# A change to a kernel

A Trainium2 kernel in Tile for eight cores. Each change is traced through the code before it is run; then its result is given, and at the end why.

## The inputs

From the reference program:

~~~python
kernel_name = 'mk_adaln_d1_jaxref_r8_4649f5'
~~~

The reference program's inputs, by name, type and shape, before any split over the cores:

~~~text
L0_attn_x: bfloat16 [4, 512, 256]
L0_attn_attn_norm_w: bfloat16 [256]
L0_attn_ffn_norm_w: bfloat16 [256]
L0_attn_w_qkv: bfloat16 [768, 256]
L0_attn_w_o: bfloat16 [256, 256]
L0_attn_w_up: bfloat16 [1024, 256]
L0_attn_w_down: bfloat16 [256, 512]
L0_ffn_Wg: bfloat16 [704, 256]
L0_ffn_Wu: bfloat16 [704, 256]
L0_ffn_Wd: bfloat16 [256, 704]
L0_ffn_Wr: bfloat16 [8, 256]
L0_ffn_Ag: bfloat16 [8, 16, 256]
L0_ffn_Bg: bfloat16 [8, 704, 16]
L0_ffn_Au: bfloat16 [8, 16, 256]
L0_ffn_Bu: bfloat16 [8, 704, 16]
L0_ffn_Ad: bfloat16 [8, 16, 704]
L0_ffn_Bd: bfloat16 [8, 256, 16]
L0_c: bfloat16 [4, 256]
L0_wmod: bfloat16 [256, 1536]
~~~

## The kernel

This version passes the check below. Parts that the changes do not touch are left out, as marked.

~~~python
import ml_dtypes
import numpy as np
from concourse import mybir
from concourse.libnrt import PhysicalAddress, get_dma_mask_from_physical, logical_to_physical_core_id
BF = mybir.dt.bfloat16
F32 = mybir.dt.float32
F16 = mybir.dt.float16
ALU = mybir.AluOpType
ACT = mybir.ActivationFunctionType
AX = mybir.AxisListType
NEG = -1.0e30
EPS = 1e-5
def input_shard_spec():
    all8 = ("core_a", "core_b", "hbm")
    return {
        "L0_attn_w_o": (all8, None),
        "L0_attn_w_up": (all8, None),
        "L0_attn_w_down": (all8, None),
        "L0_ffn_Wg": (all8, None),
        "L0_ffn_Wu": (all8, None),
        "L0_ffn_Wd": (all8, None),
        "L0_ffn_Ag": (all8, None, None),
# ... lines 23 to 30 left out
def _consts():
# ... lines 32 to 44 left out
    sin = np.sin(ang) * np.where(half == 1, 1.0, -1.0)[:, None]
    pm = ((p[:, None] // 8) % 4 == np.arange(4)[None, :]).astype(np.float64)
    iota = np.tile(np.repeat(np.arange(8.0), 16), (128, 1))
    bfc = np.concatenate([ident, perm, tri, i32, pm, ones] + lm + [iota], 1).astype(ml_dtypes.bfloat16)
    return bfc, np.concatenate([cos, sin], 1).astype(np.float32)
def kernel(tc, ins, outs):
    nc = tc.nc
    V, S, G, T = nc.vector, nc.scalar, nc.gpsimd, nc.tensor
# ... lines 53 to 62 left out
    ):
        def wt(name, shape, dt=BF):
            return W.tile(shape, dt, name=name)
        def at(name, shape, dt=BF):
            return A.tile(shape, dt, name=name)
        held = []
        def pbank(i, dt=F32):
            return P.tile([128, 512 if dt == F32 else 1024], dt, name="p%d" % i, bufs=1)
        def bank(dt=F32):
            return pbank(held.pop(0), dt)
        D = nc.sync.dma_start
# ... lines 74 to 90 left out
        def shard(name, key, n, d, src=None):
            t = wt(name, [n, d])
            D(out=t[:], in_=ins[key][:, :] if src is None else src)
            return t
# ... lines 95 to 120 left out
        idh = wt("idh", [128, 128], F16)
        nwf = wt("nwf", [128, 2], F32)
        TS = [slice(0, 128), slice(128, 256)]
        h = at("h", [128, 2, 256], F32)
# ... lines 125 to 128 left out
        xh = at("xh", [128, 2, 256], F16)
        sq = at("sq", [128, 2, 256])
        rq = at("rq", [128, 2], F32)
        dq = at("dq", [128, 2, 128], F16)
        qks = at("qks", [128, 4, 256], F32)
        modrow = at("modrow", [128, 512], F32)
        W_WO, W_UP, W_DN, W_G, W_U, W_WD, W_AG, W_AU, W_AD, W_BG, W_BU, W_BD, W_N = 0, 64, 320, 448, 624, 800, 992, 1024, 1056, 1152, 1240, 1328, 1360
        FO = [0, 128, 256, 384, 512, 576]
# ... lines 137 to 139 left out
        def allw(o, n, p=slice(0, 128), r=slice(0, 8)):
            return allA[p, r, o:o + n] if o < W_WD else allB[p, r, o - W_WD:o - W_WD + n]
        def tr(pt, o, src):
            T.transpose(pt[0:src.shape[1], o:o + src.shape[0]], src, ident[0:src.shape[0], 0:src.shape[0]])
# ... lines 144 to 150 left out
        bz5 = at("bz5", [128, 2, 128])
        pm = wt("pm", [128, 4], F32)
        hm = wt("hm", [128, 4, 128], F16)
        i32x = wt("i32x", [128, 32, 16])
        zero = wt("zero", [128, 512])
        mhalf = wt("mhalf", [128, 1], F32)
# ... lines 157 to 161 left out
        GR = [slice(32 * g, 32 * g + 32) for g in range(4)]
        nm = at("nm", [128, 2, 2, 4, 4])
        dg = at("dg", [128, 2, 2, 32, 16])
        pTs = [A.tile([128, 32, 128], F16, name="pT%d" % b) for b in range(2)]
        ctxT = at("ctxT", [128, 2, 256], F16)
        x2 = at("x2", [128, 2, 256], F32)
        x2T = at("x2T", [128, 2, 256], F16)
        g2 = at("g2", [128, 512], F32)
        gmg = at("gmg", [128, 512], F32)
        modc = at("modc", [128, 4], F32)
        def wmov(o, n=32):
            return allw(o, n)
        def upw(f, kc):
            return allA[:, f, W_UP + 128 * kc:W_UP + 128 * kc + 128]
        def warm(n, rhs=None, i=6):
            pw = pbank(i)
            for _ in range(n):
                T.matmul(pw[:], lhsT=zero[:, 0:128] if rhs is None else idh[:], rhs=zero[:] if rhs is None else rhs, start=True, stop=True)
        def qk_project(c):
            pa = bank()
            for w, o in ((wqk, 0), (rotT, 256)):
                for kc in (1, 0):
                    T.matmul(pa[:, o:o + 256], lhsT=w[:, c % 2, kc, c // 2], rhs=hT[:, kc], start=kc == 1, stop=kc == 0)
            return pa
        more, F = {}, {}
        def scale(c):
            V.tensor_tensor(qkT[:, c], qks[:, c], more["prq"][:, 0:256], ALU.mult)
        def mask(c, b, E):
            src = qkT[:, c, TS[b]]
            if E is not S:
                E.tensor_tensor(mqk[:, c, b], src.unsqueeze(1).to_broadcast([128, 4, 128]), hm[:], ALU.mult)
            for j in range(4 if E is S else 0):
                S.activation(mqk[:, c, b, j], src, ACT.Copy, scale=pm[:, j:j + 1])
        def pass1(dst, b, c, ch):
            n = 32 * ch + 32
            for ps in GR:
                T.matmul(dst[ps], lhsT=qkT[ps, c, b * 128 + 32 * ch:b * 128 + 32 * ch + 32], rhs=mqk[ps, 2 + c, b, :, 0:n], start=True, stop=False, skip_group_check=True)
            d4 = dst.rearrange("p (j k) -> p j k", j=4)
            for ps in GR:
                T.matmul(d4[ps, :, n - 32:n], lhsT=ident[ps, ps], rhs=tri[ps].unsqueeze(1).to_broadcast([32, 4, 32]), start=False, stop=True, skip_group_check=True)
        smax = {}
        def scores1(b, c, part):
            x = bank()
            if part == 3:
                pass1(x[:], b, c, 3)
                smax[b, c, 3] = x[:]
            elif part == 2:
                pass1(x[:, 0:384], b, c, 2)
                pass1(x[:, 384:512], b, c, 0)
                smax[b, c, 2], smax[b, c, 0] = x[:, 0:384], x[:, 384:512]
            else:
                pass1(x[:, 0:256], b, c, 1)
                smax[b, c, 1] = x[:, 0:256]
        def rmax(b, c, ch):
            V.tensor_reduce(nm[:, b, c, :, ch], smax[b, c, ch].rearrange("p (j k) -> p j k", k=32 * ch + 32), AX.X, ALU.max, negate=True)
        def diag(b, c):
            V.tensor_tensor(dg[:, b, c], nm[:, b, c].rearrange("p j h -> p (j h)").unsqueeze(1).to_broadcast([128, 32, 16]), i32x[:], ALU.mult)
        def scores2(b, c):
            s2 = smax[b, c] = [bank() for _ in range(4)]
            for g, ps in enumerate(GR):
                T.matmul(s2[g][:], lhsT=ones[ps], rhs=dg[ps, b, c].rearrange("p q (j h) -> p j h q", j=4), start=True, stop=False, skip_group_check=True)
            for ch in range(4):
                for g, ps in enumerate(GR):
                    T.matmul(s2[g][:].rearrange("p (j h q) -> p j h q", j=4, h=4)[:, :, ch], lhsT=cbf[ps, 452 + 128 * ch:580 + 128 * ch],
                             rhs=i32[ps].unsqueeze(1).to_broadcast([32, 4, 32]), start=False, stop=False, skip_group_check=True)
            for g, ps in enumerate(GR):
                T.matmul(s2[g][:], lhsT=qkT[ps, 2 + c, TS[b]], rhs=mqk[ps, c, b], start=False, stop=True, skip_group_check=True)
        def exps(b, c, g):
            h0 = c * 16 + g * 4
            S.activation(pTs[b][:, h0:h0 + 4].rearrange("p a k -> p (a k)"), smax[b, c][g][:], ACT.Exp, scale=8 ** -0.5)
        def context_mm(b, c, cx):
            for hh in range(16 * c, 16 * c + 16):
                T.matmul(cx[:, hh * 9:hh * 9 + 9], lhsT=pTs[b][:, hh], rhs=v9[:, b, hh], start=True, stop=True)
        gab = at("gab", [128, 512], F32)
        gsg = at("gsg", [128, 512], F32)
# ... lines 237 to 241 left out
        ow = at("ow", [128, 2, 2, 128], F16)
        nid = at("nid", [128, 128])
        zT = at("zT", [128, 2, 2, 128], F16)
        zm = at("zm", [128, 2, 2, 2, 128])
# ... lines 246 to 254 left out
        def gate(j):
            s = slice(256 * j, 256 * j + 256)
            V.tensor_scalar(gsg[:, s], g2[:, s], 0.0, 0.5, ALU.is_ge, ALU.subtract)
            yield
            V.scalar_tensor_tensor(gab[:, s], gmg[:, s], 0.5, gsg[:, s], ALU.max, ALU.mult)
            yield
        class Block:
            def __init__(self, b):
                self.b, self.ts = b, TS[b]
                self.hna = at("hna%d" % b, [128, 256], F16)
                self.u8, self.v8 = self.small("u8", 8), self.small("v8", 8)
            def small(self, name, n=1, dt=F32):
                return at("%s%d" % (name, self.b), [128, n], dt)
            def cx(self, c, cx=None):
                self.cxt = getattr(self, "cxt", None)
                if self.cxt is None:
                    self.cxt = bank()
                context_mm(self.b, c, self.cxt)
            def cxa(self):
                self.cx(0)
            def cxb(self):
                self.cx(1)
            def rc(self, c=None):
                if c in (None, 0):
                    self.rcp = at("rc%d" % self.b, [128, 32, 1], F32)
                    self.cnt = at("cn%d" % self.b, [128, 256], F16)
                H = slice(0, 32) if c is None else slice(16 * c, 16 * c + 16)
                V.reciprocal(self.rcp[:, H], self.cxt[:, 0:288].rearrange("p (h d) -> p h d", d=9)[:, H, 8:9])
            def cn(self, c=None):
                H = slice(0, 32) if c is None else slice(16 * c, 16 * c + 16)
                V.tensor_tensor(self.cnt[:].rearrange("p (h d) -> p h d", d=8)[:, H], self.cxt[:, 0:288].rearrange("p (h d) -> p h d", d=9)[:, H, 0:8],
                                self.rcp[:, H].to_broadcast([128, H.stop - H.start, 8]), ALU.mult)
            def transposed(self, src, pt):
                for kc in range(2):
                    T.transpose(pt[:, kc * 128:kc * 128 + 128], src[:, kc * 128:kc * 128 + 128], idh[:])
                return pt
            def Tc(self, c=None):
                if c is None:
                    self.ptc = self.transposed(self.cnt, bank(F16))
                else:
                    if c == 0:
                        self.ptc = bank(F16)
                    T.transpose(self.ptc[:, c * 128:c * 128 + 128], self.cnt[:, c * 128:c * 128 + 128], idh[:])
            def ct(self, c=None):
                k = slice(0, 2) if c is None else slice(c, c + 1)
                V.tensor_copy(ctxT[:, k, self.ts], self.ptc[:, 0:256].rearrange("p (k t) -> p k t", k=2)[:, k])
            def wo(self, c=None):
                if c in (None, 0):
                    self.po = bank()
                for kc in range(2) if c is None else (c,):
                    T.matmul(self.po[:, 0:256], lhsT=ctxT[:, kc, self.ts], rhs=wmov(W_WO + 32 * kc), start=kc == 0, stop=kc == 1)
            def rc0(self):
                self.rc(0)
            def rc1(self):
                self.rc(1)
            def cn0(self):
                self.cn(0)
            def cn1(self):
                self.cn(1)
            def Tc0(self):
                self.Tc(0)
            def Tc1(self):
                self.Tc(1)
            def ct0(self):
                self.ct(0)
            def ct1(self):
                self.ct(1)
            def wo0(self):
                self.wo(0)
            def wo1(self):
                self.wo(1)
            def x2(self):
                V.tensor_tensor(x2[:, self.b], h[:, self.b], self.po[:, 0:256], ALU.add)
            def sq(self):
                junk = R.tile([128, 256], BF, name="junk")
                self.msq = self.small("msq")
                V.tensor_tensor_reduce(junk[:], x2[:, self.b], x2[:, self.b], 1.0 / 256, EPS, ALU.mult, ALU.add, self.msq[:])
            def pw(self):
                self.rs = self.small("par")
                G.tensor_tensor(self.rs[:], self.msq[:], mhalf[:], ALU.pow)
            def hn(self):
                V.tensor_scalar(self.hna[:], x2[:, self.b], self.rs[:], None, ALU.mult)
            def T(self):
                self.pt = self.transposed(self.hna, bank(F16))
            def xT0(self):
                V.tensor_scalar(x2T[:, 0, self.ts], self.pt[:, 0:128], nwf[:, 0:1], None, ALU.mult)
            def xT1(self):
                V.tensor_scalar(x2T[:, 1, self.ts], self.pt[:, 128:256], nwf[:, 1:2], None, ALU.mult)
            def xS0(self):
                S.activation(x2T[:, 0, self.ts], self.pt[:, 0:128], ACT.Copy, scale=nwf[:, 0:1])
            def xS1(self):
                S.activation(x2T[:, 1, self.ts], self.pt[:, 128:256], ACT.Copy, scale=nwf[:, 1:2])
            def ha(self):
                S.activation(self.hna[:], x2[:, self.b], ACT.Copy, scale=self.rs[:])
            def Ga(self):
                G.tensor_tensor(xg[:, self.b], x2[:, self.b], ga, ALU.mult)
            def Gb(self):
                G.tensor_tensor(xg[:, self.b], xg[:, self.b], x_sb[:, self.b], ALU.add)
            def U(self, f):
                pg = bank()
                for o, fo in ((0, f), (128, 4 + f)):
                    for kc in range(2):
                        T.matmul(pg[:, o:o + 128], lhsT=upw(fo, kc), rhs=x2T[:, kc, self.ts], start=kc == 0, stop=kc == 1)
                self.up = getattr(self, "up", {})
                self.up[f] = R.tile([128, 128], F32, name="slu", bufs=16), pg
            def u(self, f):
                sg, pg = self.up[f]
                S.activation(sg[:], pg[:, 0:128], ACT.Silu)
            def a(self, f):
                sg, pg = self.up[f]
                V.scalar_tensor_tensor(aT[:, f, self.ts], sg[:], 2.0 ** -6, pg[:, 128:256], ALU.mult, ALU.mult)
            def W(self):
                self.pd = bank()
                for f in range(4):
                    T.matmul(self.pd[:, 0:256], lhsT=aT[:, f, self.ts], rhs=dng[:, f] if self.b else wmov(W_DN + 32 * f), start=f == 0, stop=f == 3)
            def t(self):
                self.t3 = at("t3%d" % self.b, [128, 256], F32)
                V.scalar_tensor_tensor(self.t3[:], self.pd[:, 0:256], 64.0, ga, ALU.mult, ALU.mult)
            def x(self):
                if self.b:
                    V.scalar_tensor_tensor(x3[:, self.b], self.pd[:, 0:256], 64.0, xg[:, self.b], ALU.mult, ALU.add)
                else:
                    V.tensor_tensor(x3[:, self.b], self.t3[:], xg[:, self.b], ALU.add)
            def n(self):
                self.st = self.small("st2", 6)
                V.bn_stats(self.st[:], x3[:, self.b])
            def g(self):
                self.mv = self.small("mv2", 2)
                V.bn_aggr(self.mv[:], self.st[:])
            def p(self):
                ve, self.rs = self.small("pbv"), self.small("pbr")
                V.tensor_scalar(ve[:], self.mv[:, 1:2], EPS, None, ALU.add)
                G.tensor_tensor(self.rs[:], ve[:], mhalf[:], ALU.pow)
            def h(self):
                self.hnt = at("hnb%d" % self.b, [128, 256], F16)
                V.tensor_scalar(self.hnt[:], x3[:, self.b], self.mv[:, 0:1], self.rs[:], ALU.subtract, ALU.mult)
            def E0(self):
                self.Ev(0)
            def E1(self):
                self.Ev(1)
            def F0(self):
                self.Ea(0)
            def F1(self):
                self.Ea(1)
            def Ev(self, kc):
                V.tensor_scalar(h2T[:, kc, self.ts], self.pth[:, kc * 128:kc * 128 + 128], modc[:, 2 + kc:3 + kc], modc[:, kc:kc + 1], ALU.mult, ALU.add)
            def Ea(self, kc):
                S.activation(h2T[:, kc, self.ts], self.pth[:, kc * 128:kc * 128 + 128], ACT.Identity, scale=modc[:, 2 + kc:3 + kc], bias=modc[:, kc:kc + 1])
            def L(self):
                self.pl = bank()
                for kc in range(2):
                    T.matmul(self.pl[:, 0:8], lhsT=h2T[:, kc, self.ts], rhs=arT[:, kc, 256:264], start=kc == 0, stop=kc == 1)
            def Z(self):
                self.pz = pz = bank()
                for i in range(2):
                    for kc in range(2):
                        T.matmul(pz[:, i * 128:i * 128 + 128], lhsT=arT[:, kc, i * 128:i * 128 + 128], rhs=h2T[:, kc, self.ts], start=kc == 0, stop=kc == 1)
            def zc(self):
                S.copy(zT[:, self.b].rearrange("p a b -> p (a b)"), self.pz[:, 0:256])
            def m(self):
                self.m8 = self.small("m8", 8)
                V.max(self.m8[:], self.pl[:, 0:8])
            def i(self):
                self.ix = self.small("ix", 8, mybir.dt.uint32)
                V.max_index(self.ix[:], self.m8[:], self.pl[:, 0:8])
            def f(self):
                self.ixf = self.small("ixf", 8)
                V.tensor_copy(self.ixf[:], self.ix[:])
            def o(self):
                V.tensor_scalar(oh[:, self.b, 0], iota, self.ixf[:, 0:1], None, ALU.is_equal)
            def o1(self):
                V.tensor_scalar(oh[:, self.b, 1], iota, self.ixf[:, 1:2], None, ALU.is_equal)
            def P(self):
                self.pm1 = bank()
                T.matmul(self.pm1[:, 0:128], lhsT=oh[:, self.b, 0], rhs=ident, start=True, stop=True)
                T.matmul(self.pm1[:, 128:256], lhsT=oh[:, self.b, 1], rhs=ident, start=True, stop=False)
                T.matmul(self.pm1[:, 128:256], lhsT=oh[:, self.b, 0], rhs=nid[:], start=False, stop=True)
            def expand(self, E, src, k):
                E.tensor_tensor(zm[:, self.b, :, k], src.unsqueeze(1).to_broadcast([128, 2, 128]), zT[:, self.b], ALU.mult)
            def z0(self):
                self.expand(V, self.pm1[:, 0:128], 0)
            def z1(self):
                self.expand(V, self.pm1[:, 128:256], 1)
            def zs(self):
                self.pmk = at("pmk%d" % self.b, [128, 128])
                S.copy(self.pmk[:], self.pm1[:, 128:256])
            def zp(self):
                self.expand(G, self.pmk[:], 1)
            def ra(self):
                self.d8 = self.small("d8", 8)
                V.tensor_scalar(self.d8[:], self.m8[:], self.m8[:, 0:1], None, ALU.subtract)
            def rt(self):
                self.t8 = self.small("t8", 8)
                S.activation(self.t8[:], self.d8[:], ACT.Tanh, scale=0.5)
            def rb(self):
                V.tensor_scalar(self.u8[:], self.t8[:], -1.0, 1.0, ALU.mult, ALU.add)
            def rv(self):
                V.tensor_scalar(self.v8[:], self.t8[:], 1.0, None, ALU.add)
            def rd(self):
                V.reciprocal(self.u8[:], self.u8[:])
            def re(self):
                self.e8, self.s1 = self.small("e8", 8), self.small("s1", 2)
                V.tensor_tensor_reduce(self.e8[:], self.v8[:], self.u8[:], 1.0, 0.0, ALU.mult, ALU.add, self.s1[:, 0:1])
            def rf(self):
                V.reciprocal(self.s1[:, 1:2], self.s1[:, 0:1])
            def rg(self):
                V.tensor_scalar(self.v8[:, 0:2], self.e8[:, 0:2], self.s1[:, 1:2], None, ALU.mult)
            def rh(self):
                for k in range(2):
                    S.activation(ow[:, self.b, k], idh[:], ACT.Copy, scale=self.v8[:, k:k + 1])
            def R(self):
                self.pm2 = pm2 = bank()
                for k in range(2):
                    T.matmul(pm2[:, k * 128:k * 128 + 128], lhsT=oh[:, self.b, k], rhs=ow[:, self.b, k], start=True, stop=True)
            def rm(self):
                S.copy(mw[:, self.b].rearrange("p a b -> p (a b)"), self.pm2[:, 0:256])
            def H(self):
                self.pth = self.transposed(self.hnt, bank(F16))
        NP = [slice(0, 128)] * 5 + [slice(64, 128)]
        def moe(b):
            st, pend = {}, {}
            def base(f):
# ... lines 477 to 489 left out
                sg = R.tile([128, 128], F32, name="slu", bufs=16)
                ub = R.tile([128, 128], F32, name="upb", bufs=12)
# ... lines 492 to 495 left out
            def slot(f, k):
# ... lines 497 to 506 left out
                sk = R.tile([128, 128], F32, name="slk", bufs=16)
                pend[f, "yw"[k]] = lambda: S.activation(sk[n], gate, ACT.Silu)
                uk = R.tile([128, 128], F32, name="upk", bufs=12)
# ... lines 510 to 513 left out
            def down(f):
                first = not acc
                if first:
                    acc.append(bank())
                T.matmul(acc[0][:, 0:256], lhsT=adT[:, f], rhs=hs[:, b, f], start=first, stop=False, skip_group_check=True)
            accb = []
            def down_base(f):
                first = not accb
                if first:
                    accb.append(bank())
                T.matmul(accb[0][:, 0:256], lhsT=hb[:, b, f], rhs=allw(W_WD + 32 * f, 32), start=first, stop=False, skip_group_check=True)
            def tail_base():
                t = R.tile([128, 256], F32, name="t4")
                x4 = st["x4"] = R.tile([128, 256], F32, name="x4")
                V.tensor_tensor(t[:], accb[0][:, 0:256], gb, ALU.mult)
                yield
                G.tensor_tensor(x4[:], t[:], x3[:, b], ALU.add)
                yield
            def tail():
                pzd, pf = acc[0][:, 0:256], acc[0][:, 256:512]
                zd = R.tile([128, 2, 128], BF, name="zd")
                V.tensor_tensor(zd[:].rearrange("p a b -> p (a b)"), pzd, mw[:, b].rearrange("p a b -> p (a b)"), ALU.mult)
                yield
                for k in range(2):
                    T.matmul(pf, lhsT=zd[:, k], rhs=bdg[:], start=False, stop=k == 1, skip_group_check=True)
                yield
                V.tensor_tensor(mine[b][:], pf, st["x4"][:], ALU.add)
                yield
            return dict(B=base, S=lambda f: slot(f, 0), V=lambda f: slot(f, 1), D=down, d=down_base, tail=tail(), tailb=tail_base(), **{k: lambda f, k=k: pend[f, k]() for k in "cubqsvywghlm"})
        ET = mybir.EngineType
        with tc.manual_schedule(engines={ET.Activation, ET.DVE, ET.Pool, ET.PE}):
# ... lines 545 to 555 left out
            st = [at("stx%d" % b, [128, 6], F32) for b in range(2)]
            ve, rs, vq = (at(n, [128, 2], F32) for n in ("vex", "rsx", "vq"))
            V.tensor_scalar(sc[:], th[:], 1.0, 0.5, ALU.add, ALU.mult)
            V.bn_stats(st[0][:], x_sb[:, 0])
# ... lines 560 to 573 left out
            warm(2, None, 7)
            am, sm, aw, sw = (at(n, [128, 2], F32) for n in ("am", "sm", "aw", "sw"))
            def on(name, f, *a, **k):
                F[name] = lambda: f(*a, **k)
            def stage(f):
                F[f.__name__] = f
                return f
            on("am", S.activation, am[:], cols[:, 2:4], ACT.Copy, bias=1.0)
            on("sm", S.copy, sm[:], cols[:, 0:2])
            on("aw", V.scalar_tensor_tensor, aw[:], cols[:, 2:4], 1.0, nw[:, 0:2], ALU.add, ALU.mult)
            on("sw", V.tensor_tensor, sw[:], cols[:, 0:2], nw[:, 0:2], ALU.mult)
            for b in range(2):
                on("xh%d" % b, V.tensor_scalar, xh[:, b], x_sb[:, b], mv[b][:, 0:1], rs[:, b:b + 1], ALU.subtract, ALU.mult)
            def w_transposes(e):
                pq = more["wt", e] = bank(BF)
                for kc in range(2):
                    for w in range(2):
                        o = kc * 256 + w * 128
                        T.transpose(pq[:, o:o + 128], qkv_n[:, e + 2 * w, kc * 128:kc * 128 + 128], ident)
            def w_rotated(e):
                pr = more["wr", e] = bank()
                for kc in range(2):
                    for w in range(2):
                        o = kc * 256 + w * 128
                        T.matmul(pr[:, o:o + 128], lhsT=qkv_n[:, e + 2 * w, kc * 128:kc * 128 + 128], rhs=perm, start=True, stop=True)
            def w_copy(E, dst, key, e):
                (E.copy if E is S else E.tensor_copy)(dst[:, e].rearrange("p k w n -> p (k w n)"), more[key, e][:, 0:512])
            for e in range(2):
                on("wt%d" % e, w_transposes, e)
                on("wr%d" % e, w_rotated, e)
                for n, E in (("s", S), ("v", V)):
                    on("wc%d%s" % (e, n), w_copy, E, wqk, "wt", e)
                    on("wd%d%s" % (e, n), w_copy, E, rotT, "wr", e)
            px = {}
            def x_transpose(b, kc):
                if kc not in px:
                    px[kc] = bank(F16)
                T.transpose(px[kc][:, b * 128:b * 128 + 128], xh[:, b, kc * 128:kc * 128 + 128], idh[:])
            def squares(kc):
                S.activation(sq[:, kc], px[kc][:, 0:256], ACT.Square, scale=am[:, kc:kc + 1], bias=sm[:, kc:kc + 1])
            def hidden(kc):
                V.tensor_scalar(hT[:, kc], px[kc][:, 0:256], aw[:, kc:kc + 1], sw[:, kc:kc + 1], ALU.mult, ALU.add)
            for kc in range(2):
                for b in range(2):
                    on("px%d%d" % (b, kc), x_transpose, b, kc)
                on("sq%d" % kc, squares, kc)
                on("hT%d" % kc, hidden, kc)
            on("hm", G.tensor_copy, hm[:], cbf[:, 320:324].unsqueeze(2).to_broadcast([128, 4, 128]))
            on("i32x", G.tensor_copy, i32x[:], i32.unsqueeze(2).to_broadcast([128, 32, 16]))
            on("pm", G.tensor_copy, pm[:], cbf[:, 320:324])
            for k in range(2):
                on("shb%d" % k, G.tensor_copy, shb[:, k], shi[:, k:k + 1].to_broadcast([128, 128]))
            @stage
            def pAu():
                more["pA"] = bank(BF)
                for kc in range(2):
                    ks = slice(kc * 128, kc * 128 + 128)
                    tr(more["pA"], W_UP + 128 * kc, up_n[:, ks])
                    tr(more["pA"], W_G + 88 * kc, wg_n[:, ks])
                    tr(more["pA"], W_U + 88 * kc, wu_n[:, ks])
            @stage
            def pAw():
                for kc in range(2):
                    tr(more["pA"], W_WO + 32 * kc, wo_n[:, kc * 128:kc * 128 + 128])
                for f in range(4):
                    tr(more["pA"], W_DN + 32 * f, dn_n[:, f * 128:f * 128 + 128])
            F["pAc"] = lambda: S.copy(partA[:], more["pA"][:, 0:W_WD])
            @stage
            def pB():
                pB = more["pB"] = bank(BF)
                for f in range(6):
                    tr(pB, W_WD - 800 + 32 * f, wd_n[:, FO[f]:FO[f] + 128])
                    tr(pB, W_AD - 800 + 16 * f, ad_n[:, FO[f]:FO[f] + 128])
                for kc in range(2):
                    ks = slice(kc * 128, kc * 128 + 128)
                    tr(pB, W_AG - 800 + 16 * kc, ag_n[:, ks])
                    tr(pB, W_AU - 800 + 16 * kc, au_n[:, ks])
                for key, o in (("Bg", W_BG), ("Bu", W_BU), ("Bd", W_BD)):
                    tr(pB, o - 800, lo_n[key][:].rearrange("p e r -> p (e r)"))
            @stage
            def pBc():
                S.copy(partB[:, 0:W_BG - W_WD], more["pB"][:, 0:W_BG - W_WD])
                S.activation(partB[:, W_BG - W_WD:W_N - W_WD], more["pB"][:, W_BG - W_WD:W_N - W_WD], ACT.Copy, scale=2.0)
            @stage
            def ccA():
                more["gather"] = tc.collective(replica_groups=[list(range(8))], shared_outs=[allA[:], allB[:]], sems=2)
                cc = more["cc"] = more["gather"].__enter__()
                cc.remote_dma_broadcast_einops(allA[:], partA[:], remote_sem=cc.sems[0], repeat="R p f -> S p R f")
            @stage
            def ccB():
                cc = more["cc"]
                cc.remote_dma_broadcast_einops(allB[:], partB[:], remote_sem=cc.sems[1], repeat="R p f -> S p R f")
            @stage
            def ccW():
                cc = more["cc"]
                cc.wait_inc(cc.sems[0], 16, acquire=[allA[:]])
                cc.wait_inc(cc.sems[1], 16, acquire=[allB[:]])
                more["gather"].__exit__(None, None, None)
            @stage
            def pms():
                more["pms"] = bank()
                for b in range(2):
                    for kc in range(2):
                        T.matmul(more["pms"][:, b:b + 1], lhsT=sq[:, kc, TS[b]], rhs=mcol[:], start=kc == 0, stop=kc == 1)
            F["vq"] = lambda: V.tensor_scalar(vq[:], more["pms"][:, 0:2], EPS, None, ALU.add)
            on("rq", G.tensor_tensor, rq[:], vq[:], mhalf[:].to_broadcast([128, 2]), ALU.pow)
            for b in range(2):
                on("dq%d" % b, V.tensor_scalar, dq[:, b], idh[:], rq[:, b:b + 1], None, ALU.mult)
            @stage
            def prq():
                more["prq"] = bank()
                T.matmul(more["prq"][:, 0:256], lhsT=oneh[:], rhs=dq[:].rearrange("p b t -> p (b t)"), start=True, stop=True)
            def project(c):
                more["qp", c] = qk_project(c)
            def rope(c):
                t12 = more["t12", c] = R.tile([128, 2, 256], F32, name="t12", bufs=4)
                V.tensor_tensor(t12[:].rearrange("p w (b t) -> p w b t", b=2), more["qp", c][:].rearrange("p (w b t) -> p w b t", w=2, b=2),
                                cf[:].rearrange("p (w t) -> p w t", w=2).unsqueeze(2).to_broadcast([128, 2, 2, 128]), ALU.mult)
            for c in range(4):
                on("qp%d" % c, project, c)
                on("ro%d" % c, rope, c)
                F["ra%d" % c] = lambda c=c: G.tensor_tensor(qks[:, c], more["t12", c][:, 0], more["t12", c][:, 1], ALU.add)
                on("sc%d" % c, scale, c)
                for b in range(2):
                    on("mk%d%d" % (c, b), mask, c, b, S if c < 2 and (b == 0) else G)
                    on("mv%d%d" % (c, b), mask, c, b, V)
            @stage
            def pvt():
                more["pvt"] = bank(BF)
                for kc in range(2):
                    for c in range(2):
                        T.transpose(more["pvt"][:, kc * 256 + c * 128:kc * 256 + c * 128 + 128], qkv_n[:, 4 + c, kc * 128:kc * 128 + 128], ident)
            F["wvc"] = lambda: S.copy(wv[:].rearrange("p k n -> p (k n)"), more["pvt"][:, 0:512])
            @stage
            def pv():
                more["pv"] = bank()
                for b in range(2):
                    for kc in range(2):
                        T.matmul(more["pv"][:, 256 * b:256 * b + 256], lhsT=hT[:, kc, TS[b]], rhs=wv[:, kc], start=kc == 0, stop=kc == 1)
            for b in range(2):
                F["v9%d" % b] = lambda b=b: S.activation(v9[:, b, :, 0:8], more["pv"][:, 256 * b:256 * b + 256].rearrange("p (h d) -> p h d", d=8), ACT.Copy, scale=rq[:, b:b + 1])
            @stage
            def pmod():
                more["pmod"] = bank()
                for o in (256, 0):
                    for i in range(2):
                        T.matmul(more["pmod"][:, o:o + 256], lhsT=shb[:, i], rhs=wmod[:, i, o:o + 256], start=i == 0, stop=i == 1)
            F["mo1"] = lambda: S.activation(modrow[:, 256:512], more["pmod"][:, 256:512], ACT.Copy, bias=1.0)
            F["mo0"] = lambda: S.copy(modrow[:, 0:256], more["pmod"][:, 0:256])
            for b in range(2):
                on("hm%d" % b, G.tensor_tensor, h[:, b], xh[:, b], modrow[:, 256:512], ALU.mult)
                on("ha%d" % b, G.tensor_tensor, h[:, b], h[:, b], modrow[:, 0:256], ALU.add)
                for c in range(2):
                    for n in (3, 2, 1):
                        on("s1%d%d%d" % (b, c, n), scores1, b, c, n)
                    for n in range(4):
                        on("rx%d%d%d" % (b, c, n), rmax, b, c, n)
                        on("ex%d%d%d" % (b, c, n), exps, b, c, n)
                    on("di%d%d" % (b, c), diag, b, c)
                    on("s2%d%d" % (b, c), scores2, b, c)
            on("jk", S.activation, jk2[:], pTs[1][0:1, 31, 127:128], ACT.Silu)
            on("scx", G.tensor_tensor, sc[:], sc[:], shi[:], ALU.subtract)
            for k in range(2):
                on("shb%d" % (2 + k), G.tensor_copy, shb[:, 2 + k], sc[:, k:k + 1].to_broadcast([128, 128]))
            on("nwf", G.tensor_copy, nwf[:], nw[:, 2:4])
            on("nid", G.tensor_scalar, nid[:], ident, -1.0, None, ALU.mult)
            for n, o in (("g", W_AG), ("u", W_AU)):
                for kc in range(2):
                    p = 0 if n == "g" else 128
                    on("ar%s%d" % (n, kc), G.tensor_copy, arT[:, kc, p:p + 128].rearrange("p (r f) -> p r f", r=8), allw(o + 16 * kc, 16))
            on("adt", G.tensor_copy, adT[:].rearrange("p f (r e) -> p r f e", r=8), allw(W_AD, 96).rearrange("p r (f e) -> p r f e", f=6))
            @stage
            def dma():
                for kc in range(2):
                    D(out=gT[:, kc].rearrange("p (r f) -> p r f", r=8), in_=allw(W_G + 88 * kc, 88))
                    D(out=uT[:, kc].rearrange("p (r f) -> p r f", r=8), in_=allw(W_U + 88 * kc, 88))
                for dst, o in ((bgT, W_BG), (buT, W_BU)):
                    D(out=dst[:].rearrange("p (r f) -> p r f", r=8), in_=allw(o, 88))
                for i, (o, ob) in enumerate(((W_G, W_BG), (W_U, W_BU))):
                    D(out=gu5[:, :, 64 * i:64 * i + 64], in_=allA[:, 7, o:o + 176].rearrange("p (k f) -> p k f", k=2)[:, :, 24:88])
                    D(out=bz5[:, i, 64 * i:64 * i + 64], in_=allB[:, 7, ob - W_WD + 24:ob - W_WD + 88])
            blocks = [Block(0), Block(1)]
            def pg():
                more["pg"] = pg = bank()
                for j, o in enumerate((512, 1280)):
                    for i in range(4):
                        T.matmul(pg[:, 256 * j:256 * j + 256], lhsT=shb[:, i], rhs=wmod[:, i % 2, o:o + 256], start=i == 0, stop=i == 3)
            def pga():
                S.copy(g2[:], more["pg"][:])
            def pgb():
                S.activation(gmg[:], more["pg"][:], ACT.Abs, scale=2.0)
            def mc():
                more["mc"] = mc = bank()
                for j, n in enumerate((3, 4)):
                    for kc in range(2):
                        for i in range(2):
                            T.matmul(mc[:, 2 * j + kc:2 * j + kc + 1], lhsT=wmod[:, i, n * 256 + kc * 128:n * 256 + kc * 128 + 128],
                                     rhs=shi[:, i:i + 1], start=i == 0, stop=i == 1)
                for kc in range(2):
                    T.matmul(mc[:, 8 + 8 * kc:16 + 8 * kc], lhsT=wr_n[:, kc * 128:kc * 128 + 128], rhs=ident[:, 0:8], start=True, stop=True)
            def mca():
                mc = more["mc"]
                S.copy(modc[:, 0:2], mc[:, 0:2])
                S.activation(modc[:, 2:4], mc[:, 2:4], ACT.Copy, bias=1.0)
                S.copy(arT[:, :, 256:264], mc[:, 8:24].rearrange("p (k e) -> p k e", k=2))
            def dn(f):
                G.tensor_tensor(dng[:, f].rearrange("p (r n) -> p r n", r=8), wmov(W_DN + 32 * f), ga.rearrange("p (r n) -> p r n", r=8), ALU.mult)
            def bd():
                G.tensor_tensor(bdg[:].rearrange("p (r n) -> p r n", r=8), wmov(W_BD), gb.rearrange("p (r n) -> p r n", r=8), ALU.mult)
            singles = dict(F, bd=bd, dn0=lambda: dn(0), dn1=lambda: dn(1), dn2=lambda: dn(2), dn3=lambda: dn(3), pg=pg, pga=pga, pgb=pgb, mc=mc, mca=mca)
            script = """
                am sm xh0 aw sw xh1 wt0@0 wr0@1 px00@5 px01@6 px10 px11 wt1@2 wr1@3 wc0s wd0v sq0 hT1 sq1 hT0 wc1s wd1s hm i32x pm shb0 shb1 pAu@7 qp0@5 pms@4 vq rq
                qp2@6 ro0 ra0 ro2 ra2 dq0 dq1 pvt@0 wvc qp3@3 pAw pAc prq@4 pv@1 v90 v91 ro3 ra3 qp1@5 pB@2 pBc ccA sc0 sc2 mv20 sc3 mk30 mv30 s1003@0 s1002@1 s1001@2
                pmod@7 mk00 mv00 mo1 mo0 ro1 ra1 ccB mk21 mv21 mk31 mv31 mk01 mv01 rx003 rx002 sc1 mk10 mv10 rx000 rx001 di00 s1013@7 s1012@6 s1011@5 s200@3,0,1,2
                rx013 rx012 rx010 rx011 di01 ex000 ex001 ex002 ex003 s1103@3 s201@4,7,6,5 s1102@0 s1101@1 rx103 rx102 rx100 rx101 di10 ex010 ex011 ex012 ex013 mk11
                mv11 hm0 ha0 hm1 ha1 ccW s1113@4 s1112@7 s1111@6 s210@2,3,0,1 rx113 rx112 rx110 rx111 di11 ex100 ex101 ex102 ex103 cxa.0@5 cxb.0 s211@2,4,7,6 ex110
                ex111 ex112 ex113 jk scx shb2 shb3 nwf arg0 arg1 aru0 aru1 dma nid adt rc.0 cn.0 Tc.0@3 ct.0 wo.0@0 cxa.1@1 x2.0 sq.0 pw.0 rc0.1 cn0.1 Tc0.1@3 ct0.1
                cxb.1 rc1.1 pg@2 pga pgb cn1.1 hn.0 ha.0 k0 Tc1.1 T.0@7 ct1.1 xT0.0 xT1.0 xS0.0 xS1.0 wo0.1@5 wo1.1 U0.0@4 U1.0@3 u0.0 x2.1 k0 U2.0@0 u1.0 a0.0 sq.1
                pw.1 U3.0@1 u2.0 Ga.0 Gb.0 a1.0 u3.0 a2.0 a3.0 W.0@6 k1 mc@7 mca t.0 x.0 hn.1 ha.1 n.0 T.1@5 g.0 p.0 xT0.1 xT1.1 xS0.1 xS1.1 k1 dn0 dn1 dn2 dn3 bd
                Ga.1 Gb.1 h.0 U0.1@2 u0.1 U1.1@4 u1.1 H.0@5 a0.1 U2.1@3 u2.1 E0.0 E1.0 F0.0 F1.0 U3.1@0 u3.1 L.0@5 Z.0@6 zc.0 a1.1 m.0 a2.1 i.0 a3.1 f.0 B50@1 c50 u50
                W.1@7 o.0 B00@2 c00 u00 x.1 o1.0 P.0@5 B10@4 c10 u10 z0.0 z1.0 zs.0 zp.0 b50 q50 b00 q00 B20@3 c20 u20 n.1 b10 q10 g.1 B30@0 c30 u30 b20 q20 p.1 S50
                y50 S00 y00 ra.0 s50 g50 l50 rt.0 S10 y10 s00 g00 l00 V50 w50 h.1 b30 q30 S20 y20 s10 g10 l10 V00 w00 H.1@7 v50 h50 m50 rb.0 rv.0 D50@6 B40@1 c40 u40
                S30 y30 v00 h00 m00 s20 g20 l20 V10 w10 E0.1 E1.1 F0.1 F1.1 b40 q40 L.1@7 Z.1@5 zc.1 D00 v10 h10 m10 s30 g30 l30 V20 w20 S40 y40 rd.0 re.0 m.1 D10 i.1
                v20 h20 m20 s40 g40 l40 V30 w30 f.1 B51@2 c51 u51 o.1 o1.1 V40 w40 P.1@7 D20 b51 q51 v30 h30 m30 B01@4 c01 u01 z0.1 z1.1 zs.1 zp.1 v40 h40 m40 D30 b01
                q01 rf.0 rg.0 ra.1 B11@3 c11 u11 rt.1 S51 y51 D40 d50@5 d00 d10 d20 d30 d40 j0 j0 b11 q11 rb.1 rv.1 rh.0 s51 g51 l51 S01 y01 B21@0 c21 u21 R.0@1 rm.0
                i0 b21 q21 rd.1 re.1 V51 w51 s01 g01 l01 S11 y11 B31@7 c31 u31 i0 b31 q31 v51 h51 m51 V01 w01 s11 g11 l11 S21 y21 D51@5 i0 rf.1 rg.1 v01 h01 m01 B41@1
                c41 u41 b41 q41 V11 w11 s21 g21 l21 S31 y31 D01 rh.1 v11 h11 m11 V21 w21 s31 g31 l31 S41 y41 D11 R.1@2 rm.1 v21 h21 m21 V31 w31 s41 g41 l41 D21 v31
                h31 m31 V41 w41 d51@6 d01 d11 d21 d31 d41 j1 j1 D31 v41 h41 m41 D41 i1 i1 i1"""
            ms = [moe(0), moe(1)]
            gates = [gate(0), gate(1)]
            warmers = [(1, pTs[0][:, 12:16].rearrange("p a k -> p (a k)")), (3, pTs[1][:, 28:32].rearrange("p a k -> p (a k)")),
                       (5, aT[:, 3, TS[0]].unsqueeze(1).to_broadcast([128, 4, 128])),
                       (2, x2T[:, 1, TS[0]].unsqueeze(1).to_broadcast([128, 4, 128]))]
            for w in script.split():
                w, _, i = w.partition("@")
                held[:] = [int(n) for n in i.split(",")] if i else []
                if w in singles:
                    singles[w]()
                elif "." in w:
                    name, b = w.split(".")
                    if name[-1].isdigit() and name[0] in "Uua":
                        getattr(blocks[int(b)], name[0])(int(name[1]))
                    else:
                        getattr(blocks[int(b)], name)()
                elif w[0] == "k":
                    next(gates[int(w[1])])
                elif w[0] == "W":
                    n, rhs = warmers[int(w[1])]
                    warm(n, rhs, held.pop(0))
                elif w[0] == "j":
                    next(ms[int(w[1])]["tailb"])
                elif w[0] == "i":
                    next(ms[int(w[1])]["tail"])
                else:
                    ms[int(w[2])][w[0]](int(w[1]))
        dst = out[:, :, :].rearrange("b (h k p) d -> p (b h) k d", h=2, k=2)
        def chip(arm):
            first = arm.logical - arm.logical % 8
            return [logical_to_physical_core_id(first + r, arm.node_id_4, trn_type="TRN2") for r in range(8)]
        with tc.collective(replica_groups=[list(range(8))], shared_outs=[land[:]], sems=2) as cc:
            for b in range(2):
                for arm in tc.SwitchCoreId([mybir.EngineType.Pool, mybir.EngineType.SP]):
                    rank, phys = arm.logical % 8, chip(arm)
                    if rank:
                        pa = PhysicalAddress.from_phys(phys[0], node_id=arm.node_id_4)
                        cc.remote_dma(land[:, b, rank - 1, :], mine[b][:], remote_sem=cc.sems[b], pid=pa.pnc, routing_id=pa.rid,
                                      dma_engine_mask=get_dma_mask_from_physical(phys[rank], phys[0]))
                    else:
                        if b == 0:
                            cc.wait_entry_barrier(synchronizes=[land[:, 0]])
                        nc.sync.dma_start(out=dst[:, 0, b, :], in_=mine[b][:])
                        n = sum(bin(get_dma_mask_from_physical(phys[r], phys[0])).count("1") for r in range(1, 8))
                        cc.wait_inc(cc.sems[b], n, acquire=[land[:, b]])
                        nc.sync.dma_start(out=dst[:, 1:8, b, :], in_=land[:, b])
~~~

## The check

Each version is built for the chip and then run in the instruction-level simulator with its race detector on. The run must end, and the outputs must be finite and agree with the reference within bounds. A version can fail by a data race, a semaphore race, a deadlock, NaN or inf, wrong values, a read of memory that it has not written, or a refusal by the build. The simulator fills memory that was never written with NaN and refuses most reads of bytes that still belong to an earlier tile. Tile gives a tile its slot at its first write; tiles of one tag take their slots in the order in which the code first writes them, while other ready work may be reordered; a deadlock over slots is found when the kernel is built.

## Change 1, to the kernel above

~~~diff
--- before.py
+++ after.py
@@ -782,23 +782,21 @@
                 G.tensor_tensor(bdg[:].rearrange("p (r n) -> p r n", r=8), wmov(W_BD), gb.rearrange("p (r n) -> p r n", r=8), ALU.mult)
             singles = dict(F, bd=bd, dn0=lambda: dn(0), dn1=lambda: dn(1), dn2=lambda: dn(2), dn3=lambda: dn(3), pg=pg, pga=pga, pgb=pgb, mc=mc, mca=mca)
             script = """
-                am sm xh0 aw sw xh1 wt0@0 wr0@1 px00@5 px01@6 px10 px11 wt1@2 wr1@3 wc0s wd0v sq0 hT1 sq1 hT0 wc1s wd1s hm i32x pm shb0 shb1 pAu@7 qp0@5 pms@4 vq rq
-                qp2@6 ro0 ra0 ro2 ra2 dq0 dq1 pvt@0 wvc qp3@3 pAw pAc prq@4 pv@1 v90 v91 ro3 ra3 qp1@5 pB@2 pBc ccA sc0 sc2 mv20 sc3 mk30 mv30 s1003@0 s1002@1 s1001@2
-                pmod@7 mk00 mv00 mo1 mo0 ro1 ra1 ccB mk21 mv21 mk31 mv31 mk01 mv01 rx003 rx002 sc1 mk10 mv10 rx000 rx001 di00 s1013@7 s1012@6 s1011@5 s200@3,0,1,2
-                rx013 rx012 rx010 rx011 di01 ex000 ex001 ex002 ex003 s1103@3 s201@4,7,6,5 s1102@0 s1101@1 rx103 rx102 rx100 rx101 di10 ex010 ex011 ex012 ex013 mk11
-                mv11 hm0 ha0 hm1 ha1 ccW s1113@4 s1112@7 s1111@6 s210@2,3,0,1 rx113 rx112 rx110 rx111 di11 ex100 ex101 ex102 ex103 cxa.0@5 cxb.0 s211@2,4,7,6 ex110
-                ex111 ex112 ex113 jk scx shb2 shb3 nwf arg0 arg1 aru0 aru1 dma nid adt rc.0 cn.0 Tc.0@3 ct.0 wo.0@0 cxa.1@1 x2.0 sq.0 pw.0 rc0.1 cn0.1 Tc0.1@3 ct0.1
-                cxb.1 rc1.1 pg@2 pga pgb cn1.1 hn.0 ha.0 k0 Tc1.1 T.0@7 ct1.1 xT0.0 xT1.0 xS0.0 xS1.0 wo0.1@5 wo1.1 U0.0@4 U1.0@3 u0.0 x2.1 k0 U2.0@0 u1.0 a0.0 sq.1
-                pw.1 U3.0@1 u2.0 Ga.0 Gb.0 a1.0 u3.0 a2.0 a3.0 W.0@6 k1 mc@7 mca t.0 x.0 hn.1 ha.1 n.0 T.1@5 g.0 p.0 xT0.1 xT1.1 xS0.1 xS1.1 k1 dn0 dn1 dn2 dn3 bd
-                Ga.1 Gb.1 h.0 U0.1@2 u0.1 U1.1@4 u1.1 H.0@5 a0.1 U2.1@3 u2.1 E0.0 E1.0 F0.0 F1.0 U3.1@0 u3.1 L.0@5 Z.0@6 zc.0 a1.1 m.0 a2.1 i.0 a3.1 f.0 B50@1 c50 u50
-                W.1@7 o.0 B00@2 c00 u00 x.1 o1.0 P.0@5 B10@4 c10 u10 z0.0 z1.0 zs.0 zp.0 b50 q50 b00 q00 B20@3 c20 u20 n.1 b10 q10 g.1 B30@0 c30 u30 b20 q20 p.1 S50
-                y50 S00 y00 ra.0 s50 g50 l50 rt.0 S10 y10 s00 g00 l00 V50 w50 h.1 b30 q30 S20 y20 s10 g10 l10 V00 w00 H.1@7 v50 h50 m50 rb.0 rv.0 D50@6 B40@1 c40 u40
-                S30 y30 v00 h00 m00 s20 g20 l20 V10 w10 E0.1 E1.1 F0.1 F1.1 b40 q40 L.1@7 Z.1@5 zc.1 D00 v10 h10 m10 s30 g30 l30 V20 w20 S40 y40 rd.0 re.0 m.1 D10 i.1
-                v20 h20 m20 s40 g40 l40 V30 w30 f.1 B51@2 c51 u51 o.1 o1.1 V40 w40 P.1@7 D20 b51 q51 v30 h30 m30 B01@4 c01 u01 z0.1 z1.1 zs.1 zp.1 v40 h40 m40 D30 b01
-                q01 rf.0 rg.0 ra.1 B11@3 c11 u11 rt.1 S51 y51 D40 d50@5 d00 d10 d20 d30 d40 j0 j0 b11 q11 rb.1 rv.1 rh.0 s51 g51 l51 S01 y01 B21@0 c21 u21 R.0@1 rm.0
-                i0 b21 q21 rd.1 re.1 V51 w51 s01 g01 l01 S11 y11 B31@7 c31 u31 i0 b31 q31 v51 h51 m51 V01 w01 s11 g11 l11 S21 y21 D51@5 i0 rf.1 rg.1 v01 h01 m01 B41@1
-                c41 u41 b41 q41 V11 w11 s21 g21 l21 S31 y31 D01 rh.1 v11 h11 m11 V21 w21 s31 g31 l31 S41 y41 D11 R.1@2 rm.1 v21 h21 m21 V31 w31 s41 g41 l41 D21 v31
-                h31 m31 V41 w41 d51@6 d01 d11 d21 d31 d41 j1 j1 D31 v41 h41 m41 D41 i1 i1 i1"""
+                sm wt0@7 wr0@0 xh0 shb1 wt1@1 am aw px01@2 sw wc0s shb0 xh1 i32x px10@4 px00 sq0 px11 wd0v pmod@3 W0@7 wr1@7 scx hT1 sq1 hT0 pAu@0 qp2@5 nid wd1s
+                pms@2 vq hm pvt@4 ro2 wc1s qp0@6 pAw qp3@1 rq ra2 wvc pv@4 ro0 dq1 ra0 mo0 dq0 ro3 shb3 pm prq@6 mo1 pAc v90 sc2 qp1@3 ra3 W0@1 sc0 mv20 ro1 pB@1 ccA
+                sc3 s1002@0 s1003@5 rx000 ra1 pBc ccB rx003 mk30 mk21 mk31 mk01 W0@3 s1001@3 rx002 mk00 hm1 sc1 s1013@6 s1011@0 s1012@5 v91 rx001 di00 s200@3,4,1,2
+                mk11 mk10 shb2 hm0 ex003 ccW s1101@7 rx013 rx012 ex002 s1102@6 rx010 rx011 rx101 ex000 di01 rx100 rx102 ex001 s1103@0 rx103 di10 s201@7,2,1,5 ex010
+                s1111@6 rx111 nwf ha1 s1112@3 rx112 s1113@0 rx110 ex011 s210@7,4,6,2 ex013 ex012 cxa.0@5 rx113 ex101 ex102 cxb.0 di11 s211@4,0,1,6 rc.0 cn.0 ex100
+                Tc.0@5 ct.0 ha0 ex103 cxa.1@7 wo.0@5 x2.0 ex113 rc0.1 ex110 pg@6 ex111 ex112 sq.0 cxb.1 dma aru0 pga cn0.1 pw.0 Tc0.1@1 rc1.1 pgb arg0 hn.0 cn1.1 mc@0
+                ct0.1 k0 T.0@5 xT0.0 aru1 Tc1.1 ct1.1 xT1.0 arg1 k0 wo0.1@7 jk wo1.1 U0.0@1 U1.0@5 mca x2.1 sq.1 adt u0.0 a0.0 U2.0@6 Ga.0 pw.1 u1.0 a1.0 U3.0@7 Gb.0
+                dn3 u2.0 a2.0 dn1 u3.0 W0@0 ha.1 a3.0 W.0@1 W0@7 k1 T.1@7 xS0.1 t.0 x.0 n.0 g.0 xS1.1 U1.1@1 dn2 U0.1@7 U2.1@6 p.0 u0.1 a0.1 U3.1@5 u1.1 a1.1 h.0
+                H.0@1 u3.1 u2.1 a2.1 a3.1 dn0 E0.0 E1.0 k1 W.1@7 W0@5 L.0@5 m.0 B00@1 B50@6 c00 u50 c50 Z.0@0 B30@4 B20@2 Ga.1 zc.0 i.0 Gb.1 b50 ra.0 f.0 x.1 o1.0 o.0
+                n.1 u00 rt.0 c20 B10@7 b00 rb.0 u20 g.1 c10 rd.0 P.0@0 B40@5 W0@3 u30 p.1 d50@3 u10 b10 c30 z0.0 rv.0 d00 b20 c40 S10 z1.0 b30 u40 y10 S00 h.1 re.0
+                S50 y00 s10 b40 y50 g50 S20 S30 d10 H.1@0 bd s00 y30 rf.0 E0.1 E1.1 s30 S40 y20 V10 g20 V50 V00 w10 V20 w50 w00 v10 d20 w20 L.1@0 m.1 d30 v50 y40 i.1
+                ra.1 rg.0 l50 f.1 V30 g40 w30 v30 h00 m00 Z.1@7 zc.1 d40 V40 w40 B31@0 rt.1 rh.0 D50@1 B51@4 o1.1 c51 B01@7 l20 o.1 c31 v40 rb.1 B11@6 P.1@5 v20 c11
+                j0 rd.1 z0.1 B41@2 u51 b51 c01 z1.1 l40 u31 B21@3 c21 u21 b31 b21 D00 S51 y51 D10 j0 c41 S31 q11 q01 y31 D20 S11 rv.1 s51 y11 S01 q41 S21 y01 y21 re.1
+                g01 d51@5 s31 s11 V51 w51 S41 d01 rf.1 V31 y41 s21 V01 w31 v51 d11 rg.1 l01 v31 V11 w01 V21 d21 g41 v01 w11 v11 R.0@4 V41 w21 rm.0 D30 v21 D40 i0 l41
+                d31 d41 D51@4 j1 D01 rh.1 w41 D11 i0 R.1@3 v41 rm.1 D21 D31 i0 j1 D41 i1 W0@2 i1 i1"""
             ms = [moe(0), moe(1)]
             gates = [gate(0), gate(1)]
             warmers = [(1, pTs[0][:, 12:16].rearrange("p a k -> p (a k)")), (3, pTs[1][:, 28:32].rearrange("p a k -> p (a k)")),
~~~

### Trace

Step 1. The diff has one hunk, and it replaces the whole `script` string. The functions, tiles and pools are unchanged. Four things move:
- the token order, and so the issue order on each engine;
- the bank number after `@`, which selects a PSUM tag `p0` to `p7`, each with `bufs=1`;
- the positions of `ccA`, `ccB`, `ccW` and `dma`;
- new tokens `W0@7`, `W0@1`, `W0@3`, `W0@0`, `W0@5` and `W0@2`. These touch a PSUM tag, `idh` and `pTs[0]`.

`warmers` appears as unchanged context.

Step 2. Bank tags in the opening trips: does any new `bank()` replace a tile that a later token still reads?
- `wt0@7` is read by `wc0s`, which comes before the next use of bank 7 (`W0@7`).
- `wr0@0` is read by `wd0v`, before `pAu@0`.
- `wt1@1` is read by `wc1s`, before `qp3@1`.
- `px01@2` makes `px[1]`, and `px11` fills its other half. It is read by `hT1` and `sq1`, before `pms@2`.
- `px10@4` makes `px[0]`, and `px00` fills its other half. It is read by `sq0` and `hT0`, before `pvt@4`.
- `pmod@3` is read by `mo0` and `mo1`, both before `qp1@3`.

The order of `px` is reversed for kc 0, but `if kc not in px` takes the bank on whichever call comes first. No clash appears in this stretch.

Step 3. Operands in the same stretch: are they written before they are read?
- `squares(0)` needs `am` and `sm`. Both are traced before `sq0`.
- `hidden(kc)` needs `aw` and `sw`. Both come before `hT1`.
- `pmod` needs `shb[:, 0]` and `shb[:, 1]`. `shb1` and `shb0` both come earlier.
- `qp2@5` uses `w[:, c % 2, ...]` with c = 2, so index 0. `wc0s` and `wd0v` wrote that index.
- `qp3@1` uses index 1, which `wd1s` and `wc1s` write before it.

These close on the script order itself.

Step 4. How does the loop parse `W0@7`, just after `pmod@3`? `w.partition("@")` gives w = `W0` and held = [7]. `singles` is built from `F` plus `bd`, `dn0`..`dn3`, `pg`, `pga`, `pgb`, `mc`, `mca`. No printed `on` or `stage` registers `W0`. There is no dot in the token, and `w[0] == "k"` is false.

The branch `elif w[0] == "W":` is therefore taken: `n, rhs = warmers[int(w[1])]`, then `warm(n, rhs, held.pop(0))`. The old script contained `W.0` and `W.1`, which go through the dotted branch to `Block.W`, and it had no `W` followed directly by a digit. This branch is newly exercised.

Step 5. What does it read? `warmers[0]` is `(1, pTs[0][:, 12:16].rearrange("p a k -> p (a k)"))`. So n = 1, and rhs is 4 × 128 = 512 F16 columns on 128 partitions. In `warm`, rhs is not None, so the instruction is `T.matmul(pw[:], lhsT=idh[:], rhs=rhs, start=True, stop=True)` into a new `p7` tile.

The shapes are legal: K = 128, M = 128, N = 512, and the fp32 output fills exactly one 2 KiB bank. Both operands are F16 in SBUF. By the PSUM page of the Trainium skill, a matmul output may fill one bank, so size is no objection. The earlier reader of bank 7, `wc0s`, has already been traced.

Step 6. Who writes `pTs[0][:, 12:16]` before that first `W0`? The printed writer of `pTs` is `exps`: `S.activation(pTs[b][:, h0:h0 + 4]...)` with `h0 = c * 16 + g * 4`. Slots 12 to 15 need b = 0, c = 0, g = 3, which is token `ex003`.

In the new script the tokens run: `pmod@3 W0@7 wr1@7 ...`, then `ra3 W0@1 sc0`, then `mk01 W0@3 s1001@3`, and only after `s200@3,4,1,2 mk11 mk10 shb2 hm0` comes `ex003`. The first three `W0` tokens all precede it. No other `ex00g` writes those heads: g = 0, 1, 2 cover 0:4, 4:8 and 8:12, and c = 1 starts at 16.

Step 7. Could another write supply the bytes? `pTs` is created as `A.tile([128, 32, 128], F16, name="pT%d" % b)` with no fill beside it. Its other printed uses are reads: `context_mm`, and `jk` on `pTs[1]`. Gaps such as lines 237 to 241 and 545 to 555 are left out and are not guessed at.

Step 8. Could a scheduler move `ex003` ahead? The stream sits inside `tc.manual_schedule` for Activation, DVE, Pool and PE. In any case `ex003` reads `smax[0, 0][3]`, the bank from `s200`, which depends through `di00` and `nm` on `qkT`. Tracing the warm matmul before the write makes it a reader with no earlier writer. The later write gets a write-after-read edge on it, which holds `ex003` behind the matmul. The first `W0` therefore reads bytes that nothing has written. The tile does not even have a slot yet, because a slot comes with its first write.

Step 9. Does it matter that `pw` is thrown away? No token reads that `p7` tile, and `wr1@7` starts a fresh one, so the output numbers would not change. The operand read itself is still the failure: the SBUF bytes hold NaN, or belong to no written tile, at the moment the PE streams them.

Step 10. The remaining places, briefly.
- `W0@0`, `W0@5` and the others after `ex003` read written `pTs[0]`.
- `ccA` follows `pAc`, and `ccB` follows `pBc`, so both broadcast sources are written. `ccW` follows both.
- `prq@6` is read last by `sc1`, before `s1013@6`.
- `v91` reads `pv@4` before `s200@3,4,1,2` takes bank 4.
- `mc@0` is read by `mca` before `W0@0`.

None of these outranks step 6.

Step 11. Weighing. The read of `pTs[0][:, 12:16]` by the first `W0@7` happens on every schedule, very early, before any exponent is computed. A build-time refusal of an unwritten tile, or a NaN report from the matmul, would be other faces of the same fault. The forecast is that the version fails first on a read of memory that was never written.

Verdict before the run: it reads memory that it has not written, or goes out of bounds (chance of passing: 7 in 100).

### Result

The version read memory that it had not written, or went out of bounds.

~~~text
concourse.bass_interp.WorkerFailure: Worker process crashed during simulation: 1 (exit code 1), 2 (exit code 1), 3 (exit code 1), 4 (exit code 1), 5 (exit code 1), 6 (exit code 1), 7 (exit code 1), 8 (exit code 1)
Worker 1 raised RuntimeError: Attempt to read data for sbuf tensor pT0_193 (id: 67) accessed memory that's uninitialized
(The other workers' errors are in this exception's `raised`, and on stderr.)
~~~

## Trying a fix

Step 6 found it: the message's `pT0` is `pTs[0]`, read by the first `W0@7` before `ex003`; `W0@1` and `W0@3` repeat the slip. Changing `warmers[0]` to `None` cures all three and keeps the warm matmuls, because `warm` then reads `zero`, as `warm(2, None, 7)` already does.

~~~diff
--- before.py
+++ after.py
@@ -800,5 +800,5 @@
             ms = [moe(0), moe(1)]
             gates = [gate(0), gate(1)]
-            warmers = [(1, pTs[0][:, 12:16].rearrange("p a k -> p (a k)")), (3, pTs[1][:, 28:32].rearrange("p a k -> p (a k)")),
+            warmers = [(1, None), (3, pTs[1][:, 28:32].rearrange("p a k -> p (a k)")),
                        (5, aT[:, 3, TS[0]].unsqueeze(1).to_broadcast([128, 4, 128])),
                        (2, x2T[:, 1, TS[0]].unsqueeze(1).to_broadcast([128, 4, 128]))]
~~~

Every `W0` now takes both operands from `zero`, which the earlier `warm(2, None, 7)` reads before the script in the passing version. Output size, banks and token order stay, and no tile is added. The remaining risk is a fault in the rest of the new order that the early crash hid, such as in the left-out bodies of `base` and `slot`. The printed bank readers all precede reuse, so passing is likely. Chance of passing: 86 in 100.

The patched version passed the check.

The run confirms that with `(1, None)` every `W0` stays clear of `pTs[0]`, and that the rest of the new order passes the check; it was not run on a chip. The patch cures the fault and keeps all of change 1's script. It gives up the `pTs[0]` operand; the stationary operand also changes, from `idh` to `zero`. Moving the three early `W0` tokens behind `ex003` would be another place to mend, if each bank is free at the token's new place: banks 1 and 3, for example, are still to be read by `ex002` and `ex000` there. That was not run.

## Why change 1 failed

The deciding rule comes from the check: an ordinary matmul's read of never-written memory is refused, even when its result is discarded. The same `warmers` line stands in the original passing kernel, which was protected because its script has no `W0` token.

On a chip (not run) the failing read looks harmless. The product goes to a `pw` that no token reads, and the PSUM page of the Trainium skill says that a `first_mm` matmul clears the bits and overwrites, so the bank's next user, which starts with `start=True`, is unaffected.

The trace in hindsight. The forecast was right. Step 6 decided it, by placing three `W0` tokens ahead of `ex003`; steps 4 and 5 supplied the parse and the operand. Step 1's list of four is incomplete: the new script also drops tokens, such as `mv00` and `xS0.0`. The patched version keeps that script and passed, so the dropped tokens are not the fault.

Step 7 leaves out lines 237 to 241 and 545 to 555. The result settles that doubt: nothing in them had initialized all the bytes read. It also confirms that the discarded output of step 9 does not excuse the read.

Step 8's "does not even have a slot yet" stays untested, since the message reports only uninitialized memory of a named tensor. The other outcomes in step 11, a build refusal or a NaN report, did not occur. The trace named no second fault, and the patched version showed none.

To carry over. When a reordered script adds or moves a token, above all one that reaches a previously unused dispatch branch, look up its operands and find their writer earlier in the new order, even if the result is thrown away.
